# A change to a kernel

A Trainium2 kernel in raw Bass. Each change is traced through the code before it is run; then its result is given, and at the end why.

## The inputs

The reference program's inputs, by name, type and shape:

~~~text
x: float32 [8, 256, 512]
ctx_2048: float32 [8, 256, 512]
g_xattn: float32 [2]
g_ffn: float32 [2]
L0_xattn_ssm_kernel: float32 [32, 512]
L0_xattn_D: float32 [32]
L0_ffn_router_w: float32 [8, 512]
L0_ffn_gate_w: float32 [8, 512, 352]
L0_ffn_up_w: float32 [8, 512, 352]
L0_ffn_down_w: float32 [8, 352, 512]
L0_ffn_s_gate_w: float32 [512, 704]
L0_ffn_s_gate_b: float32 [704]
L0_ffn_s_up_w: float32 [512, 704]
L0_ffn_s_up_b: float32 [704]
L0_ffn_s_down_w: float32 [704, 512]
L0_ffn_s_down_b: float32 [512]
L1_xattn_Wq: float32 [512, 512]
L1_xattn_Wg: float32 [512, 512]
L1_xattn_bg: float32 [512]
L1_xattn_Wkv: float32 [1024, 512]
L1_xattn_Wo: float32 [512, 512]
L1_ffn_gamma: float32 [512]
L1_ffn_beta: float32 [512]
L1_ffn_mu: float32 [512, 16, 128]
L1_ffn_scale: float32 [1]
L1_ffn_W1: float32 [16, 512, 128]
L1_ffn_b1: float32 [16, 128]
L1_ffn_W2: float32 [16, 128, 512]
L1_ffn_b2: float32 [16, 512]
~~~

## The kernel

This version passes the check below. Parts that the changes do not touch are left out, as marked.

~~~python
import itertools
from contextlib import ExitStack, contextmanager
import numpy as np
import concourse.bass as bass
from concourse import mybir
F32, F16, I32 = mybir.dt.float32, mybir.dt.float16, mybir.dt.int32
ACT = mybir.ActivationFunctionType
ALU = mybir.AluOpType
AX = mybir.AxisListType
P = 128
B, N, D = 8, 256, 512
T = B * N
TT = T // P
KD = D // P
CH = 4 * P
# ... lines 16 to 26 left out
    def sb(name, shape, dt=F32):
        return stack.enter_context(nc.sbuf_tensor(name, shape, dt))
# ... lines 29 to 33 left out
def mixed(a, b):
    at = [((i + 0.5) / len(a), 0, o) for i, o in enumerate(a)] + [((i + 0.5) / len(b), 1, o) for i, o in enumerate(b)]
# ... lines 36 to 38 left out
class LayerNorm:
    def __init__(self, sb, sem, name, tiles=4):
# ... lines 41 to 52 left out
    def tile(self, nc, rows, t):
        nc.vector.bn_stats(self.stats[:, t, :], rows[:, t, :]).then_inc(self.stats_done, 1)
# ... lines 55 to 57 left out
    def variance(self, nc, dve, c):
# ... lines 59 to 62 left out
        nc.vector.tensor_tensor(self.gap[:, :], even_mean, odd_mean, ALU.subtract).then_inc(self.parts_done, 1)
# ... lines 64 to 91 left out
def conv_stage(nc, k, x, ctx, ssm_reversed, ssm_d, g_xattn, g_ffn, ssm_split, x1, down, down_whole, down_tail):
    PAD = D + P
    with phase(nc) as st:
        sb, ps, sem = opener(nc, st)
        c_e, q_e = (sb(n, [P, STEPS, KD, 2, WRAP, B]) for n in ("c_e", "q_e"))
        rows = {"c": sb("c_rows", [P, B, D]), "q": sb("x_rows", [P, B, D])}
# ... lines 98 to 103 left out
        prod_hi, prod_lo = (sb(f"prod_{n}", [P, 2, KD, 2, B * PAIRS], F16) for n in ("hi", "lo"))
# ... lines 105 to 126 left out
        def part(n):
            e, m = divmod(n, 3)
            rows = P if m < 2 else I_MOE - 2 * P
# ... lines 130 to 159 left out
        def rows_at(a, s):
            return bass.AP(tensor=a.tensor, offset=a.offset + s * SSM_I * D, ap=[[D, SSM_I], [STEPS * SSM_I * D, 2 * B], [1, D]])
# ... lines 162 to 165 left out
        def _(sp):
            def load(t, g, u):
                for e in range(2):
                    src = (c_t if t == "c" else x_t)[g, e, :, u * 4:u * 4 + 4, :]
                    sp.dma_start(rows[t][e * 64:e * 64 + 64, u * 4:u * 4 + 4, :], src).then_inc(loaded[t][u], 16)
            def load_res(s):
                if s >= 2:
                    sp.wait_ge(added, s - 1)
                sp.dma_start(res[:, s % 2, :], rows_at(x, s)).then_inc(res_loaded[s % 2], 16)
            def store(s):
                sp.wait_ge(added, s + 1)
                sp.dma_start(rows_at(x1, s), gated[:, s % 2, :]).then_inc(stored[s % 2], 16)
# ... lines 178 to 208 left out
        def _(pool):
# ... lines 210 to 216 left out
            def rest_of_parts(s):
                for n in parts_of(s):
                    v, rows_, _, dst = part(n)
                    pool.wait_ge(part_hi, n + 1)
                    nc.gpsimd.tensor_tensor(part_q[0:rows_, v, 1, :], part_in[0:rows_, v, :], part_q[0:rows_, v, 0, :], ALU.subtract).then_inc(part_lo, 1)
# ... lines 222 to 225 left out
            for s in range(STEPS):
# ... lines 227 to 231 left out
                if s:
                    nc.gpsimd.tensor_tensor(prod_lo[:, u].rearrange("p k e r -> p (k e r)"), prod[:, u, :],
                                            prod_hi[:, u].rearrange("p k e r -> p (k e r)"), ALU.subtract).then_inc(lo_done, 1)
# ... lines 235 to 244 left out
        def _(act):
# ... lines 246 to 250 left out
            nc.scalar.activation(ssm_q[:, 0, :], ssm[:, :], ACT.Copy).then_inc(ssm_hi, 1)
# ... lines 252 to 259 left out
            def split(s):
# ... lines 261 to 264 left out
                nc.scalar.activation(prod_hi[:, u].rearrange("p k e r -> p (k e r)"), prod[:, u, :], ACT.Copy).then_inc(hi_done, 1)
            def split_parts(s):
                for n in parts_of(s):
# ... lines 268 to 271 left out
                    nc.scalar.activation(part_q[0:rows_, v, 0, :], part_in[0:rows_, v, :], ACT.Copy).then_inc(part_hi, 1)
# ... lines 273 to 299 left out
        def _(dve):
# ... lines 301 to 303 left out
            nc.vector.tensor_tensor(ssm_q[:, 1, :], ssm[:, :], ssm_q[:, 0, :], ALU.subtract).then_inc(ssm_lo, 1)
# ... lines 305 to 359 left out
            def normalise(n):
                g, u = divmod(n, 2)
                half = rows["q"][:, u * 4:u * 4 + 4, :]
                dve.wait_ge(loaded["q"][u], (g + 1) * 32)
                for t in range(4):
                    ln.tile(nc, half, t)
                ln.variance(nc, dve, n)
            def scale(n):
                half = rows["q"][:, n % 2 * 4:n % 2 * 4 + 4, :]
# ... lines 369 to 371 left out
                for t in range(4):
                    nc.vector.tensor_scalar(blocks(xn[:, t, :]), flipped(half[:, t, :]), ln.mean[:, t:t + 1], ln.rstd[:, t:t + 1],
                                            ALU.subtract, ALU.mult).then_inc(normed, 1)
# ... lines 375 to 377 left out
            nc.vector.tensor_tensor(prod_lo[:, 0].rearrange("p k e r -> p (k e r)"), prod[:, 0, :],
                                    prod_hi[:, 0].rearrange("p k e r -> p (k e r)"), ALU.subtract).then_inc(lo_done, 1)
# ... lines 380 to 401 left out
        def _(pe):
            pe.wait_ge(ident_ready, 1)
            def turn(unit):
# ... lines 405 to 410 left out
                for half in range(2):
                    for b in range(KD):
                        row = rows["c"][:, 2 * n + half, :] if t == "c" else xn[:, 2 * (n % 2) + half, :]
                        last = nc.tensor.transpose(ring[:, bank(unit), half, b * P:(b + 1) * P], row[:, b * P:(b + 1) * P], k.ident[:, :])
                last.then_inc(turned[t], 1)
            def convolve(s, m):
# ... lines 417 to 421 left out
                for e in range(2):
                    out = ring[:, bank(unit)].rearrange("p h c -> p (h c)")[:, D + (e - 1) * B * PAIRS:D + e * B * PAIRS]
                    for n in range(m + 1):
                        t = D - P - (m - n) * P
                        w_hi, w_lo = (toep[:, u, e, q, t:t + P] for q in range(2))
                        hi, lo = (a[:, s % 2, n, e, :] for a in (prod_hi, prod_lo))
                        nc.tensor.matmul(out, w_hi, hi, start=(n == 0), stop=False)
                        nc.tensor.matmul(out, w_hi, lo, start=False, stop=False)
                        last = nc.tensor.matmul(out, w_lo, hi, start=False, stop=(n == m))
# ... lines 431 to 441 left out
            for unit in units:
                if unit[0] != "conv":
                    turn(unit)
                    continue
# ... lines 446 to 451 left out
E, I_MOE = 8, 352
I_SH = 704
MK = -(-I_MOE // P)
SK = -(-I_SH // P)
TILES = (2 * T + E * (P - 1)) // P
SLOTS = TILES * P
def rows_of(width, m):
    return min(P, width - m * P)
# ... lines 460 to 465 stand in the diff
        ln = LayerNorm(sb, sem, "x1")
        home = w.down[:, :, :, :, :].rearrange("p q e m d -> p (q e m d)")
        taken = [0]
        def lent(n):
            taken[0] += n
# ... lines 471 to 484 stand in the diff
        stage = sb("stage", [P, 2, KD * I_MOE])
        gated = sb("silu_h", [P, 4, CH])
        silu, h = gated[:, 0:2, :], gated[:, 2:4, :]
        h_hi, h_lo = sb("h_hi", [P, SK, CH], F16), sb("h_lo", [P, SK, CH], F16)
# ... lines 489 to 495 left out
        before, ones = sb("before", [P, P], F16), sb("ones", [P, P], F16)
# ... lines 497 to 508 left out
        tr = ps("tr", [P, KD, CH])
        gu = ps("gu", [P, 2, 2, CH])
        rank, total, listing = tr[:, 3, 0:TT * E], tr[:, 3, TT * E:TT * E + E], gu[:, 0, 0, 0:TILES]
        small_loaded = sem("small_loaded")
        stage_loaded = [sem(f"stage_loaded{u}") for u in range(2)]
        up_loaded = [sem(f"up_loaded{u}") for u in range(2)]
# ... lines 515 to 521 left out
        gu_done, silu_done, h_done = sem("gu_done"), sem("silu_done"), sem("h_done")
        h_hi_done, h_lo_done = sem("h_hi_done"), sem("h_lo_done")
        down_done, bias_added, out_done, out_stored = sem("down_done"), sem("bias_added"), sem("out_done"), w.x1s_stored
        consts_made, before_zeroed, chain = sem("consts_made"), sem("before_zeroed"), sem("route_chain")
        e2_done, picked_done, ranked = sem("e2_done"), sem("picked_done"), sem("ranked")
        gap_done, tokens_at, listed = sem("gap_done"), sem("tokens_at"), sem("listed")
        block = st.enter_context(nc.Block())
        x1_d, x1s_d, xn_d = (a.rearrange("(c k p) d -> p (c k) d", p=P, k=4) for a in (x1, x1s, xn_out))
# ... lines 530 to 552 stand in the diff
        def piece_ready(c, i):
            n = NP + c * 4 + i
            return piece_loaded(n)
        @block.sync
        def _(sp):
# ... lines 558 to 564 left out
            sp.dma_start(bd[:, :], s_down_b.partition_broadcast(P)).then_inc(small_loaded, 16)
            for dst, b in ((bg, s_gate_b), (bu, s_up_b)):
                sp.dma_start(dst[:, :], b).then_inc(small_loaded, 16)
            for n, piece in enumerate(pieces):
                if n == 4:
# ... lines 570 to 575 stand in the diff
                n = c * 4 + i
                src = (gate, up)[n % 2][n // 2].rearrange("(k p) i -> p k i", p=P)
                sem_, _ = piece_ready(c, i)
                sp.dma_start(stage[:, i % 2, :].rearrange("p (k i) -> p k i", k=KD), src).then_inc(sem_, 16)
# ... lines 580 to 584 left out
            for c in range(NCH):
# ... lines 586 to 593 left out
                if c < LAST:
# ... lines 595 to 597 left out
                    sp.wait_ge(gu_done, (c + 1) * SK)
# ... lines 599 to 606 left out
        def _(act):
            ln.root(nc, act, 0)
            def split_turned(c):
                for b in range(KD):
                    act.wait_ge(turned, c * KD + (b + 1))
                    nc.scalar.activation(xt_hi[:, b, :], tr[:, b, :], ACT.Copy).then_inc(xt_hi_done, 1)
            def load_down(q, first_e, end_e):
                e_ = slice(first_e, end_e)
                act.dma_start(w.down[:, q, e_, 0:2, :].rearrange("p e m d -> p e (m d)"), down_whole[:, q, e_, :]).then_inc(w.down_loaded, 16)
                act.dma_start(w.down[0:ETAIL, q, e_, 2, :], down_tail[:, q, e_, :]).then_inc(w.down_loaded, 16)
            for n, piece in enumerate(pieces):
                if n == 2:
                    split_turned(0)
                act.wait_ge(*piece_loaded(n))
                nc.scalar.activation(piece[0], staged(piece, n), ACT.Copy).then_inc(sw_hi, 1)
            def split_piece(c, i):
                act.wait_ge(*piece_ready(c, i))
                nc.scalar.activation(expert_weights(c * 4 + i)[0], stage[:, i % 2, :], ACT.Copy).then_inc(ew_hi, 1)
            def split_rows(c, t):
                if not t and c:
                    act.wait_ge(xn_stored, c * 16)
                    act.wait_ge(xq_turned, (c - 1) * 4 * 16)
                act.wait_ge(normed, c * 4 + t + 1)
# ... lines 630 to 646 stand in the diff
                if c < LAST:
                    ln.root(nc, act, c + 1)
                    for t in range(4):
                        split_rows(c + 1, t)
            act.wait_ge(xn_stored, NCH * 16)
            act.wait_ge(gu_done, NCH * SK)
# ... lines 653 to 658 left out
        def _(pool):
# ... lines 660 to 667 left out
            nc.gpsimd.iota(edges_i, pattern=[[P, TILES + 1]], base=0, channel_multiplier=0)
            nc.gpsimd.iota(row_i, pattern=[[1, P]], base=-P, channel_multiplier=0)
            pool.wait_ge(before_zeroed, 1)
            nc.gpsimd.affine_select(out=before[:, :], in_=before[:, :], compare_op=ALU.is_gt, fill=0.0,
# ... lines 672 to 680 stand in the diff
                        nc.gpsimd.tensor_tensor(lo, stage[:, m % 2, :], hi, ALU.subtract).then_inc(ew_lo, 1)
        @block.vector
        def _(dve):
            V = nc.vector
# ... lines 685 to 690 left out
            def normalise(c, u):
# ... lines 692 to 700 left out
                for t in range(4):
                    V.tensor_scalar(xn[:, t, :], rows_[:, t, :], ln.mean[:, t:t + 1], ln.rstd[:, t:t + 1],
                                    ALU.subtract, ALU.mult).then_inc(normed, 1)
# ... lines 704 to 707 left out
            V.tensor_tensor(rw_lo[:, :, :], rw[:, :, :], rw_hi[:, :, :], ALU.subtract).then_inc(sw_lo, 1)
            def rest_of_turned(c):
                for b in range(KD):
                    dve.wait_ge(xt_hi_done, c * KD + (b + 1))
                    V.tensor_tensor(xt_lo[:, b, :], tr[:, b, :], xt_hi[:, b, :], ALU.subtract).then_inc(xt_lo_done, 1)
            for n, piece in enumerate(pieces):
# ... lines 714 to 716 left out
                V.tensor_tensor(piece[1], staged(piece, n), piece[0], ALU.subtract).then_inc(sw_lo, 1)
# ... lines 718 to 721 left out
            def choose():
# ... lines 723 to 734 left out
                V.tensor_tensor(gap[:, :], best[1][:, :], best[0][:, :], ALU.subtract).then_inc(gap_done, 1)
            def lay_out():
# ... lines 737 to 741 left out
                then(V.tensor_tensor(start[:, :], tiles_to[:, :], tiles_of[:, :], ALU.subtract),
# ... lines 743 to 753 left out
            def places():
# ... lines 755 to 757 left out
                then(V.tensor_reduce(behind_count[:, :], behind[:, :, :], AX.X, ALU.add),
                     V.tensor_tensor(in_tile[:, :, 0:TILES], behind[:, :, 0:TILES], behind[:, :, 1:TILES + 1], ALU.subtract))
# ... lines 760 to 770 left out
            def rest_of_rows(c, t):
                dve.wait_ge(xq_hi_done, c * 4 + t + 1)
                V.tensor_tensor(xq[:, t, 1, :], xn[:, t, :], xq[:, t, 0, :], ALU.subtract).then_inc(xq_lo_done, 1)
            def add_out(c, t):
# ... lines 775 to 780 left out
                V.tensor_tensor(summed[:, :], tr[:, t, :], bd[:, :], ALU.add).then_inc(bias_added, 1)
                dve.wait_ge(bias_added, n + 1)
                V.scalar_tensor_tensor(x_in[u][:, t, :], summed[:, :], k.tanh_gates[:, 2:3], x_in[u][:, t, :],
                                       ALU.mult, ALU.add).then_inc(out_done, 1)
            for c in range(NCH):
# ... lines 786 to 796 stand in the diff
                    if c == LAST:
                        if m == 0:
                            dve.wait_ge(logits_read, NCH)
                            choose()
# ... lines 801 to 811 left out
            dve.wait_ge(h_lo_done, NCH * SK)
# ... lines 813 to 822 left out
        def _(pe):
            for c in range(NCH):
                for b in range(KD if c == 0 else 0):
                    for t in range(4):
                        if b == 0:
                            pe.wait_ge(normed, t + 1)
# ... lines 829 to 839 stand in the diff
                            if m == 0 and o == 0 and c == 0:
# ... lines 841 to 849 stand in the diff
                            pe.wait_ge(bias_added, (c - 1) * 4 + 1)
                        for t in range(4):
                            tok = slice(t * P, (t + 1) * P)
                            for b in range(KD):
                                for q, (x_, r_) in enumerate(((xt_hi, rw_hi), (xt_hi, rw_lo), (xt_lo, rw_hi))):
                                    last = nc.tensor.matmul(tr[:, 0, t * E:(t + 1) * E], x_[:, b, tok], r_[:, b, :],
# ... lines 856 to 867 left out
                if c == 0:
                    pe.wait_ge(sw_lo, NP + 2)
                for t in range(4):
                    tok = slice(t * P, (t + 1) * P)
                    if c:
                        pe.wait_ge(bias_added, (c - 1) * 4 + t + 1)
# ... lines 874 to 885 stand in the diff
                pe.wait_ge(tokens_at, c + 1)
                last = nc.tensor.matmul(listing, token_at[:, c, :], in_tile[:, c, 0:TILES], start=(c == 0), stop=(c == C - 1))
            last.then_inc(listed, 1)
def expert_phase(nc, k, w, xn, y_out, mu, mu_split, ctx, xw, xw_split):
    U = 3
    assert TILES % U == 0
    MT = MK - 1
    TAIL = I_MOE - MT * P
    with phase(nc) as st:
        sb, ps, sem = opener(nc, st)
        rows = sb("e_rows", [P, U, 2 * D], F16)
# ... lines 897 to 900 left out
        silu, h = sb("e_silu", [P, U, I_MOE]), sb("e_h", [P, U, I_MOE])
        h_hi, h_lo = sb("e_h_hi", [P, U, MK, P], F16), sb("e_h_lo", [P, U, MK, P], F16)
# ... lines 903 to 913 left out
        MU = {n: sem(f"mu_{n}") for n in ("ones", "squared", "added", "summed", "rooted", "floored", "inverted", "spread", "scale", "scaled", "hi", "lo",
                                          "stored")}
        expanded, silu_done, h_done = sem("e_expanded"), sem("e_silu_done"), sem("e_h_done")
        h_turned, h_hi_done, h_lo_done = sem("e_h_turned"), sem("e_h_hi_done"), sem("e_h_lo_done")
# ... lines 918 to 920 left out
        assert FIRST + PERIOD * (NJ - 1) + 11 < TILES + 3
# ... lines 922 to 933 left out
        def _(pool):
            def background(n):
# ... lines 936 to 941 left out
                for j, c in ((quarter_at(n, 14 + c // 2), c) for c in range(KD)):
                    if j is not None:
                        pool.wait_ge(MU["hi"], j * KD + c + 1)
                        nc.gpsimd.tensor_tensor(mu_q[:, 1, c, :], mu_in[:, j % 2, c, :], mu_q[:, 0, c, :], ALU.subtract).then_inc(MU["lo"], 1)
# ... lines 946 to 953 left out
            for n in range(TILES):
                if n >= U:
                    pool.wait_ge(turned[n % U], n // U * 16)
                nc.gpsimd.indirect_dma_start(rows[:, n % U, :], None, xn,
                                             bass.IndirectOffsetOnAxis(ap=k.slot_token[:, n:n + 1], axis=0)
# ... lines 959 to 963 left out
        def _(pe):
            def step(n, rounds, r, early, late):
                if early >= 1 and late <= 1:
# ... lines 967 to 971 left out
                    for dst, hi, lo in ((gate_ps, w.gate_hi, w.gate_lo), (up_ps, w.up_hi, w.up_lo)):
                        out = dst[:, b, 0:I_MOE]
                        for c in range(KD):
                            x_hi, x_lo = (xt[:, u, q * KD + c, :] for q in range(2))
                            w_hi, w_lo = (a[:, bass.ds(expert, 1), c, :].rearrange("p o i -> p (o i)") for a in (hi, lo))
# ... lines 977 to 980 left out
                if early >= 2 and late <= 2:
                    u = (r - 2) % U
                    pe.wait_ge(h_done, n - 1)
                    if early >= 3:
                        pe.wait_ge(h_lo_done, (n - 2) * 2)
                    for q in range(MK):
                        i_ = slice(q * P, min((q + 1) * P, I_MOE))
                        last = nc.tensor.transpose(h_turn[0:i_.stop - i_.start, q, :], h[:, u, i_], k.ident[:, :])
                    last.then_inc(h_turned, 1)
                if early >= 3:
                    u, b = (r - 3) % U, (r - 3) % 2
                    expert = nc.tensor.value_load(k.tile_expert[0:1, bass.ds(n - 3, 1)], min_val=0, max_val=E - 1)
                    pe.wait_ge(h_lo_done, (n - 2) * 2)
# ... lines 994 to 997 left out
                    for q in range(MK):
                        n_ = min(P, I_MOE - q * P)
                        a_hi, a_lo = (a[0:n_, u, q, :] for a in (h_hi, h_lo))
# ... lines 1001 to 1023 left out
        def _(act):
# ... lines 1025 to 1035 left out
            def step(n, rounds, r, early, late):
                if early >= 1 and late <= 1:
                    act.wait_ge(expanded, n)
                    nc.scalar.activation(silu[:, (r - 1) % U, :], gate_ps[:, (r - 1) % 2, 0:I_MOE], ACT.Silu).then_inc(silu_done, 1)
                if early >= 2 and late <= 2:
# ... lines 1041 to 1043 left out
                    for rows_, blocks in parts:
                        nc.scalar.activation(h_hi[rows_, (r - 2) % U, blocks, :], h_turn[rows_, blocks, :], ACT.Copy).then_inc(h_hi_done, 1)
            def background(n):
                i = part_at(n)
                if i is not None:
# ... lines 1049 to 1052 left out
                    nc.scalar.activation(part_q[:, v, 0, :], part_in[:, v, :], ACT.Copy).then_inc(part_hi, 1)
# ... lines 1054 to 1068 left out
                if j is not None:
                    act.wait_ge(MU["spread"], j + 1)
                    act.wait_ge(MU["scaled"], j * KD)
                    nc.scalar.activation(mu_scale[:, :], mu_ps[:, :], ACT.Copy).then_inc(MU["scale"], 1)
                for j, c in ((quarter_at(n, 9 + c // 2), c) for c in range(KD)):
                    if j is not None:
# ... lines 1075 to 1077 left out
                        nc.scalar.activation(mu_q[:, 0, c, :], mu_in[:, j % 2, c, :], ACT.Copy).then_inc(MU["hi"], 1)
# ... lines 1079 to 1083 left out
        def _(dve):
            def step(n, rounds, r, early, late):
                if early >= 1 and late <= 1:
                    dve.wait_ge(silu_done, n)
# ... lines 1088 to 1091 left out
                if early >= 2 and late <= 2:
                    dve.wait_ge(h_hi_done, (n - 1) * 2)
                    for rows_, blocks in parts:
                        nc.vector.tensor_tensor(h_lo[rows_, (r - 2) % U, blocks, :], h_turn[rows_, blocks, :],
                                                h_hi[rows_, (r - 2) % U, blocks, :], ALU.subtract).then_inc(h_lo_done, 1)
# ... lines 1097 to 1102 left out
            def background(n):
                i = part_at(n)
                if i is not None:
                    v = i % PART_BUFS
                    dve.wait_ge(part_hi, i + 1)
                    nc.vector.tensor_tensor(part_q[:, v, 1, :], part_in[:, v, :], part_q[:, v, 0, :], ALU.subtract).then_inc(part_lo, 1)
# ... lines 1109 to 1117 left out
        def _(sp):
# ... lines 1119 to 1124 left out
            def store_mu(j, c):
                sp.wait_ge(MU["hi"], j * KD + c + 1)
                sp.wait_ge(MU["lo"], j * KD + c + 1)
# ... lines 1128 to 1136 left out
            for n in range(TILES):
# ... lines 1138 to 1144 left out
                sp.dma_start_transpose(xt[:, u], rows[:, u, :]).then_inc(turned[u], 16)
# ... lines 1146 to 1161 left out
def xattn_phase(nc, k, x1s, y_rows, ctx, xw_split, bg_cols, x3, w1, w1_split, w2, w2_split, gamma, beta, scale):
    with phase(nc) as st:
        sb, ps, sem = opener(nc, st)
        X_BUFS = 3
# ... lines 1166 to 1168 left out
        bg = sb("a_bg", [P, KD])
# ... lines 1170 to 1175 left out
        ct = tuple(sb(f"a_ct_{q}", [P, KD, CH], F16) for q in ("hi", "lo"))
        xt = tuple(sb(f"a_xt_{q}", [P, KD, CH], F16) for q in ("hi", "lo"))
# ... lines 1178 to 1182 left out
        gate = sb("a_gate", [P, KD, CH])
# ... lines 1184 to 1234 left out
        READ = {"TC": (c_lo, 4), "TX": (x_lo, 4), "K": (feat_done, 8), "Q": (feat_done, 8), "V": (v_lo_done, 4), "G": (gate_exp, 4),
# ... lines 1236 to 1238 left out
        for at in schedule:
# ... lines 1240 to 1250 left out
        def _(sp):
# ... lines 1252 to 1259 left out
            sp.dma_start(bg[:, :], bg_cols).then_inc(small_loaded, 16)
# ... lines 1261 to 1286 left out
        def _(pool):
# ... lines 1288 to 1309 left out
            def step(c, op, n, bank):
                if op == "P":
                    v = n % PART_BUFS
                    pool.wait_ge(part_hi, n + 1)
                    nc.gpsimd.tensor_tensor(part_q[:, v, 1, :], part_in[:, v, :], part_q[:, v, 0, :], ALU.subtract).then_inc(part_lo, 1)
                if op == "KF":
                    pool.wait_ge(feat_hi, c * 8 + n + 1)
                    nc.gpsimd.tensor_tensor(k_lo[:, n, :], feat[:, n % 2, :], k_hi[:, n, :], ALU.subtract).then_inc(feat_lo, 1)
                    if c < NCH - 1:
                        gather(c + 1, n)
                if op == "QF":
                    pool.wait_ge(feat_hi, c * 8 + n + 5)
                    nc.gpsimd.tensor_tensor(q_lo[:, n, :], feat[:, n % 2, :], q_hi[:, n, :], ALU.subtract).then_inc(feat_lo, 1)
# ... lines 1323 to 1330 left out
                if op == "AT":
                    b, m = divmod(n, KD)
                    pool.wait_ge(a_hi_done, c * 8 + n + 1)
                    nc.gpsimd.tensor_tensor(a_lo[:, m, b * N:(b + 1) * N], weighted[:, n % 2, :], a_hi[:, m, b * N:(b + 1) * N],
                                            ALU.subtract).then_inc(a_lo_done, 1)
            run(step)
        @block.scalar
        def _(act):
# ... lines 1339 to 1351 left out
            def step(c, op, n, bank):
                if op == "P":
# ... lines 1354 to 1357 left out
                    A(part_q[:, v, 0, :], part_in[:, v, :], ACT.Copy).then_inc(part_hi, 1)
# ... lines 1359 to 1362 left out
                if op == "TC":
# ... lines 1364 to 1366 left out
                    A(ct[0][:, :, n * P:(n + 1) * P], ring[:, bank, :].rearrange("p (k i) -> p k i", i=P), ACT.Copy).then_inc(c_hi, 1)
                if op == "TX":
# ... lines 1369 to 1371 left out
                    A(xt[0][:, :, n * P:(n + 1) * P], ring[:, bank, :].rearrange("p (k i) -> p k i", i=P), ACT.Copy).then_inc(x_hi, 1)
# ... lines 1373 to 1427 left out
        def _(dve):
# ... lines 1429 to 1438 left out
            def step(c, op, n, bank):
                if op == "CB":
                    u, at = c % X_BUFS, c * 4 + n
# ... lines 1442 to 1490 left out
                if op in ("TC", "TX"):
                    hi_done, lo_done, dst = (c_hi, c_lo, ct) if op == "TC" else (x_hi, x_lo, xt)
                    tok = slice(n * P, (n + 1) * P)
# ... lines 1494 to 1512 left out
                if op == "SM":
                    b, half = divmod(n, 2)
# ... lines 1515 to 1525 left out
                if op == "AT":
                    b, m = divmod(n, KD)
                    at = c * 8 + n
# ... lines 1529 to 1549 left out
        def _(pe):
# ... lines 1551 to 1559 left out
            def step(c, op, n, bank):
# ... lines 1561 to 1585 left out
                if op == "SM":
                    b, half = divmod(n, 2)
# ... lines 1588 to 1618 left out
JE = D // SLOTS2
L2_EPS = 1e-12
BIAS_ROWS = 64 + EXPERTS2
def soft_moe_phase(nc, k, w, x3, mu_split, w1_split, b1, w2_split, b2, out):
    with phase(nc) as st:
        sb, ps, sem = opener(nc, st)
# ... lines 1625 to 1632 left out
        xt = tuple(sb(f"s_xt_{q}", [P, KD, N], F16) for q in ("hi", "lo"))
# ... lines 1634 to 1645 left out
        xw = tuple(sb(f"s_xw_{q}", [P, 2, ES], F16) for q in ("hi", "lo"))
        h32 = sb("s_h32", [P, D])
        hp = tuple(sb(f"s_h_{q}", [P, 2, D], F16) for q in ("hi", "lo"))
        G_BUFS = 3
        g = tuple(sb(f"s_g_{q}", [P, G_BUFS, D], F16) for q in ("hi", "lo"))
# ... lines 1651 to 1659 left out
        S = {**ah.S, **{n: sem(f"s_{n}") for n in names}}
# ... lines 1661 to 1683 left out
        def one(op, n, nxt=1):
# ... lines 1685 to 1698 left out
        before = (ops("X", 0, 2, 1) + ops("L", 0, 4, 1) + N1a + late("L", 4) + N1b + late("L", 5) + N2a + late("L", 6)
                  + N2b + one("B2", 0) + late("L", 7) + late("Z", 0) + N3a + late("Z", 1) + N3b + softmax_in(0) + late("Z", 2) + softmax_in(1) + late("Z", 3)
                  + softmax_in(2) + E(0) + late("Z", 4) + softmax_in(3) + E(1) + late("Z", 5) + softmax_in(4)
                  + E(2) + late("Z", 6) + softmax_in(5) + E(3) + late("Z", 7) + softmax_in(6) + softmax_in(7) + softmax_in(8) + softmax_in(9) + softmax_in(10))
# ... lines 1703 to 1710 left out
        last = [op for op in body if not op[0]]
        READ = {"X": ("xt_lo", 2), "L": ("lg_out", 2 * NJ), "D": ("dt_exp", TURNS),
# ... lines 1713 to 1731 left out
        taken = sum(op in READ for _, op, _ in before)
# ... lines 1733 to 1735 left out
        tail_ops, _ = placed(without_norm, loop_carry)
        last_ops, _ = placed(last, loop_carry)
# ... lines 1738 to 1805 left out
        def _(pool):
            def step(b, op, n, bank, prev):
# ... lines 1808 to 1814 left out
                if op == "HH":
                    pool.wait_ge(S["h_hi"], count(b, NJ, n))
                    nc.gpsimd.tensor_tensor(hp[1][:, n % 2, :], h32[:, :], hp[0][:, n % 2, :], ALU.subtract).then_inc(S["h_lo"], 1)
# ... lines 1818 to 1821 left out
        def _(act):
            A = nc.scalar.activation
            def step(b, op, n, bank, prev):
                if op == "B2":
                    act.wait_ge(S["zeroed"], 2)
                    act.wait_ge(S["b2_loaded"], 16)
                    A(b2q[0:EXPERTS2, :], b2s[:, :], ACT.Copy).then_inc(S["b2_hi"], 1)
                    A(b2q[32:32 + EXPERTS2, :], b2s[:, :], ACT.Copy).then_inc(S["b2_hi"], 1)
# ... lines 1830 to 1843 left out
                if op == "X":
# ... lines 1845 to 1847 left out
                    A(xt[0][:, :, n * P:(n + 1) * P], ring[:, bank, :].rearrange("p (k i) -> p k i", i=P), ACT.Copy).then_inc(S["xt_hi"], 1)
                if op == "L":
# ... lines 1850 to 1855 left out
                    A(lg[:, t, j * D:(j + 1) * D], ring[:, bank, :], ACT.Copy, scale=rs[:, t:t + 1]).then_inc(S["lg_out"], 1)
# ... lines 1857 to 1864 left out
                if op == "U":
                    act.wait_ge(S["dt_exp"], count(b, TURNS, n))
                    staging_free(act, ed_in, b, n)
                    A(dq[:, n % Q_BUFS, 0, :], dt[:, n % 2, :, :].rearrange("p e i -> p (e i)"), ACT.Copy).then_inc(S["ed_hi"], 1)
                if op == "E":
# ... lines 1870 to 1872 left out
                    A(lg[:, t, j * D:(j + 1) * D], lg[:, t, j * D:(j + 1) * D], ACT.Exp, bias=low[:, t:t + 1]).then_inc(S["e_done"], 1)
                if op == "T":
# ... lines 1875 to 1877 left out
                    A(eq[:, n % Q_BUFS, 0, :], lg[:, t, j * D:(j + 1) * D], ACT.Copy).then_inc(S["et_hi"], 1)
                if op == "Z":
# ... lines 1880 to 1883 left out
                    A(xw[0][:, t, j * D:(j + 1) * D], ring[:, bank, :], ACT.Copy).then_inc(S["xw_hi"], 1)
# ... lines 1885 to 1887 left out
                if op == "G":
# ... lines 1889 to 1891 left out
                    A(g[0][:, n % G_BUFS, :], ring[:, bank, :], ACT.Copy).then_inc(S["g_hi"], 1)
# ... lines 1893 to 1895 left out
        def _(dve):
            V = nc.vector
            def step(b, op, n, bank, prev):
                if op == "B2":
                    dve.wait_ge(S["b2_hi"], 1)
                    V.tensor_tensor(b2q[64:BIAS_ROWS, :], b2s[:, :], b2q[0:EXPERTS2, :], ALU.subtract).then_inc(S["b2_lo"], 1)
# ... lines 1902 to 1930 left out
                if op == "X":
                    dve.wait_ge(S["xt_hi"], count(b, 2, n))
                    tok = slice(n * P, (n + 1) * P)
                    V.tensor_tensor(xt[1][:, :, tok], ring[:, bank, :].rearrange("p (k i) -> p k i", i=P), xt[0][:, :, tok], ALU.subtract
                                    ).then_inc(S["xt_lo"], 1)
# ... lines 1936 to 1966 left out
                if op == "B":
# ... lines 1968 to 1981 left out
                    V.tensor_tensor(part_q[32:32 + EXPERTS2, :, :], turned, part_q[0:EXPERTS2, :, :], ALU.subtract).then_inc(S["part_lo"], 1)
                if op == "T":
                    j, t = divmod(n, 2)
                    dve.wait_ge(S["et_hi"], count(b, 2 * NJ, n))
                    V.tensor_tensor(eq[:, n % Q_BUFS, 1, :], lg[:, t, j * D:(j + 1) * D], eq[:, n % Q_BUFS, 0, :], ALU.subtract).then_inc(S["et_lo"], 1)
# ... lines 1987 to 1991 left out
                if op in ("H", "He"):
# ... lines 1993 to 1996 left out
                    if later(b) or n:
                        dve.wait_ge(S["h_lo"], b * NJ + n)
# ... lines 1999 to 2003 left out
                if op == "HH":
# ... lines 2005 to 2007 left out
                    V.tensor_copy(hp[0][:, n % 2, :], h32[:, :]).then_inc(S["h_hi"], 1)
                if op == "G":
                    dve.wait_ge(S["g_hi"], count(b, TURNS, n))
                    V.tensor_tensor(g[1][:, n % G_BUFS, :], ring[:, bank, :], g[0][:, n % G_BUFS, :], ALU.subtract).then_inc(S["g_lo"], 1)
# ... lines 2012 to 2020 left out
        def _(pe):
# ... lines 2022 to 2026 left out
            def step(b, op, n, bank, prev):
# ... lines 2028 to 2035 left out
                if op == "L":
# ... lines 2037 to 2039 left out
                    pe.wait_ge(S["xt_lo"], count(b, 2, t))
                    tok = slice(t * P, (t + 1) * P)
# ... lines 2042 to 2045 left out
                if op == "D":
                    pe.wait_ge(S["lg_out"], count(b, 2 * NJ, 2 * (n // 2) + 1))
                    for e in range(2):
                        for t in range(2):
                            at = (e * 2 + t) * P
# ... lines 2051 to 2059 left out
                if op == "Z":
# ... lines 2061 to 2063 left out
                    pe.wait_ge(S["xt_lo"], count(b, 2, t))
                    tok = slice(t * P, (t + 1) * P)
                    for c in range(KD):
                        last_ = three(ring[:, bank, :], [a[:, c, tok] for a in xt],
                                      [w.w1[:, j, q, c, :] for q in range(2)], c == 0, c == KD - 1)
                    last_.then_inc(S["z_done"], 1)
                if op in ("H", "Hp"):
# ... lines 2071 to 2073 left out
                    for e in range(JE):
                        s, at = slice(e * SLOTS2, (e + 1) * SLOTS2), (n * JE + e) * SLOTS2
                        for t in range(2):
                            last_ = three(ring[:, bank, s], [ed[:, 2 * n + e // 2, q, e % 2, t, :] for q in range(2)], [a[:, t, at:at + HID2] for a in xw],
                                          t == 0, t == 1)
                    last_.then_inc(S["h_done"], 1)
                if op == "G":
                    pe.wait_ge(S["h_lo"], b * NJ + n // 2 + 1)
# ... lines 2082 to 2088 left out
                if op == "C":
# ... lines 2090 to 2100 left out
                    for t in range(2):
                        at = n % 2 * N + t * P
                        last_ = three(acc[:, t, :], [a[:, n // 2 % G_BUFS, at:at + P] for a in g], [w.w2[:, n // JE, q, n % JE, :] for q in range(2)],
# ... lines 2104 to 2116 left out
        self.S = {n: sem(f"s_{n}") for n in ("small", "x_loaded", "x1_done", "x_affine", "x_gamma", "xln_done", "squared",
                                             "l2_done", "l2_floored", "l2_inverted", "rs_done")}
def transformer(nc, a, out):
    F, X = "L0_ffn_", "L1_xattn_"
# ... lines 2121 to 2128 left out
    with ExitStack() as whole:
        sb, _, _ = opener(nc, whole)
# ... lines 2131 to 2133 left out
        sb, _, sem = opener(nc, whole)
        k.ahead = RowsAhead(sb, sem)
        down_whole, down_tail = scratch("down_whole", (P, 2, E, 2 * D), F16), scratch("down_tail", (I_MOE - 2 * P, 2, E, D), F16)
        conv_stage(nc, k, a["x"], a["ctx_2048"], a["ssm_reversed"], a["L0_xattn_D"], a["g_xattn"], a["g_ffn"],
                   scratch("ssm_split", (SSM_H // 2, 2, 2, D + P), F16), x1.rearrange("(b n) d -> b n d", n=N),
                   a[F + "down_w"], down_whole, down_tail)
        with ExitStack() as routed:
            sb, _, _ = opener(nc, routed)
            k.slots, k.mix = sb("slots", [P, 2, TT], I32), sb("mix", [P, 2, TT])
            with ExitStack() as st:
# ... lines 2144 to 2152 left out
                shared_phase(nc, k, w, x1, xn, x1s, a["router_t"], a[F + "gate_w"], a[F + "up_w"], down_whole, down_tail, a[F + "s_gate_w"],
                             a["s_gate_b_cols"], a[F + "s_up_w"], a["s_up_b_cols"], a[F + "s_down_w"], a[F + "s_down_b"])
# ... lines 2155 to 2158 left out
        with ExitStack() as st:
# ... lines 2160 to 2162 left out
            F = "L1_ffn_"
            soft_moe_phase(nc, k, w, x3, mu_split, w1_split,
                           a[F + "b1"], w2_split, a[F + "b2"], out)
def columns(bias):
    blocks = -(-bias.shape[0] // P)
    filled = np.zeros(blocks * P, bias.dtype)
    filled[:bias.shape[0]] = bias
    return np.ascontiguousarray(filled.reshape(blocks, P).T)
def kernel(**inputs):
# ... lines 2172 to 2174 left out
    turned = lambda m: np.ascontiguousarray(m.T)
    ssm = a.pop("L0_xattn_ssm_kernel")
    a["ssm_reversed"] = np.zeros((ssm.shape[0], D + P), ssm.dtype)
    a["ssm_reversed"][:, :D] = ssm[:, ::-1]
    a["router_t"] = turned(a.pop("L0_ffn_router_w"))
    for new, old in (("wq_t", "Wq"), ("wg_t", "Wg"), ("wkv_t", "Wkv"), ("wo_t", "Wo")):
# ... lines 2181 to 2186 stand in the diff
    for name, value in a.items():
        value = np.ascontiguousarray(value)
        arrays[f"in_{name}"] = value
        args[name] = nc.dram_tensor(f"in_{name}", value.shape, mybir.dt.from_np(value.dtype), kind="ExternalInput").ap()
# ... lines 2191 to 2194 left out
~~~

## The check

Each version is built for the chip and then run in the instruction-level simulator with its race detector on. The run must end, and the outputs must be finite and agree with the reference within bounds. A version can fail by a data race, a semaphore race, a deadlock, NaN or inf, wrong values, a read of memory that it has not written, or a refusal by the build. The simulator fills memory that was never written with NaN and refuses most reads of bytes that still belong to an earlier tile.

## Change 1, to the kernel above

~~~diff
--- before.py
+++ after.py
@@ -460,6 +460,11 @@
 def shared_phase(nc, k, w, x1, xn_out, x1s, router_t, gate, up, down_whole, down_tail, s_gate, s_gate_b, s_up, s_up_b, s_down, s_down_b):
     C = 2 * TT
     LAST = NCH - 1
+    WHOLE = I_SH // P * P
+    assert 2 * (I_SH - WHOLE) == P
+    LOW, HIGH = slice(0, P // 2), slice(P // 2, P)
+    def rows_at(m):
+        return slice(0, P) if m < SK - 1 else HIGH
     ETAIL = I_MOE - 2 * P
     with phase(nc) as st:
         sb, ps, sem = opener(nc, st)
@@ -471,14 +476,15 @@
             return home[:, taken[0] - n:taken[0]]
         x_first = lent(2 * 4 * D).bitcast(F32).rearrange("p (t d) -> p t d", t=4)
         taken[0] = 6656
-        sg_hi, sg_lo = (lent(KD * I_SH).rearrange("p (k i) -> p k i", k=KD) for _ in range(2))
+        sg_hi, sg_lo = (lent(KD * WHOLE).rearrange("p (k i) -> p k i", k=KD) for _ in range(2))
+        taken[0] = 6656 + 2 * KD * I_SH
         xt = lent(2 * KD * CH).rearrange("p (k i) -> p k i", k=2 * KD)
         xt_hi, xt_lo = xt[:, 0:KD, :], xt[:, KD:2 * KD, :]
         xn = lent(2 * 4 * D).bitcast(F32).rearrange("p (t d) -> p t d", t=4)
         xq = lent(4 * 2 * D).rearrange("p (t q d) -> p t q d", t=4, q=2)
         assert taken[0] == home.shape[1]
         x_in = [x_first, w.x1_in[:, :, :]]
-        su_hi, su_lo = sb("su_hi", [P, KD, I_SH], F16), sb("su_lo", [P, KD, I_SH], F16)
+        su_hi, su_lo = sb("su_hi", [P, KD, P + WHOLE], F16), sb("su_lo", [P, KD, P + WHOLE], F16)
         sd_hi, sd_lo = sb("sd_hi", [P, SK, D], F16), sb("sd_lo", [P, SK, D], F16)
         rw, rw_hi, rw_lo = sb("rw", [P, KD, E]), sb("rw_hi", [P, KD, E], F16), sb("rw_lo", [P, KD, E], F16)
         bg, bu, bd = sb("bg", [P, SK]), sb("bu", [P, SK]), sb("bd", [P, D])
@@ -530,23 +536,24 @@
         pieces = []
         for hi, lo, m in ((sg_hi, sg_lo, s_gate), (su_hi, su_lo, s_up)):
             for b in range(0, KD, 2):
-                pieces.append((hi[:, b:b + 2, :], lo[:, b:b + 2, :], m[b * P:(b + 2) * P, :].rearrange("(k p) n -> p k n", p=P), P))
+                pieces.append((hi[:, b:b + 2, :], lo[:, b:b + 2, :], m[b * P:(b + 2) * P, :].rearrange("(k p) n -> p k n", p=P), slice(0, P)))
         whole = I_SH // P
         for b in range(0, whole, 2):
             e = min(b + 2, whole)
-            pieces.append((sd_hi[:, b:e, :], sd_lo[:, b:e, :], s_down[b * P:e * P, :].rearrange("(k p) n -> p k n", p=P), P))
+            pieces.append((sd_hi[:, b:e, :], sd_lo[:, b:e, :], s_down[b * P:e * P, :].rearrange("(k p) n -> p k n", p=P), slice(0, P)))
         rest_rows = I_SH - whole * P
-        pieces.append((sd_hi[0:rest_rows, whole:SK, :], sd_lo[0:rest_rows, whole:SK, :],
-                       s_down[whole * P:I_SH, :].rearrange("(k p) n -> p k n", k=1), rest_rows))
+        tail_rows = slice(0, P)
+        pieces.append((sd_hi[tail_rows, whole:SK, :], sd_lo[tail_rows, whole:SK, :],
+                       s_down[whole * P:I_SH, :].rearrange("(k p) n -> p k n", k=1), tail_rows))
         NP = len(pieces)
         assert NP % 2 == 0
         def staged(piece, n):
             hi, _, _, rows = piece
             k_, cols = hi.shape[1], hi.shape[2]
             home_ = {2: gated[:, :, :].rearrange("p a i -> p (a i)"), 3: xq.rearrange("p t q d -> p (t q d)").bitcast(F32)}.get(n, stage[:, n % 2, :])
-            return home_[0:rows, 0:k_ * cols].rearrange("p (k n) -> p k n", n=cols)
+            return home_[rows, 0:k_ * cols].rearrange("p (k n) -> p k n", n=cols)
         def piece_loaded(n):
-            return (up_loaded[n % 2], 16) if n in (2, 3) else (stage_loaded[n % 2], (n // 2 + (n < 2)) * 16)
+            return (up_loaded[n % 2], 16) if n in (2, 3) else (stage_loaded[n % 2], (n // 2 + (n < 2) + (n >= NP - 1 and n % 2)) * 16)
         def expert_weights(n):
             e, q = divmod(n, 2)
             return tuple(a[:, e:e + 1, :, :].rearrange("p o k i -> p (o k i)") for a in ((w.gate_hi, w.gate_lo), (w.up_hi, w.up_lo))[q])
@@ -570,6 +577,10 @@
                     load_x(0, 0)
                 if n >= 4:
                     sp.wait_ge(sw_lo, n - 1 if n < 6 else n + 1)
+                if n == NP - 1:
+                    for half in (LOW, HIGH):
+                        sp.dma_start(staged(piece, n)[half], piece[2]).then_inc(piece_loaded(n)[0], 16)
+                    continue
                 sp.dma_start(staged(piece, n), piece[2]).then_inc(piece_loaded(n)[0], 16)
             sp.wait_ge(sw_lo, NP + 2)
             def load_piece(c, i):
@@ -630,17 +641,18 @@
                 nc.scalar.activation(xq[:, t, 0, :], xn[:, t, :], ACT.Copy).then_inc(xq_hi_done, 1)
             for c in range(NCH):
                 for m in range(SK):
-                    r, u, n = rows_of(I_SH, m), m % 2, c * SK + m
+                    r, u, n = rows_at(m), m % 2, c * SK + m
+                    g = slice(0, r.stop - r.start)
                     act.wait_ge(gu_done, n + 1)
                     if n >= 2:
                         act.wait_ge(h_done, n - 1)
-                    nc.scalar.activation(silu[0:r, u, :], gu[0:r, u, 0, :], ACT.Silu, bias=bg[0:r, m:m + 1]).then_inc(silu_done, 1)
+                    nc.scalar.activation(silu[r, u, :], gu[g, u, 0, :], ACT.Silu, bias=bg[g, m:m + 1]).then_inc(silu_done, 1)
                     if m < 4:
                         split_piece(c, m)
                         if c == 0:
                             split_rows(0, m)
                     act.wait_ge(h_done, n + 1)
-                    nc.scalar.activation(h_hi[0:r, m, :], h[0:r, u, :], ACT.Copy).then_inc(h_hi_done, 1)
+                    nc.scalar.activation(h_hi[r, m, :], h[r, u, :], ACT.Copy).then_inc(h_hi_done, 1)
                     if c == LAST and m == 0:
                         act.wait_ge(out_stored, LAST * 16)
                         load_down(0, 0, E // 2)
@@ -672,9 +684,11 @@
                                     base=0, pattern=[[1, P]], channel_multiplier=-1).then_inc(consts_made, 1)
             for c in range(NCH):
                 for m in range(SK):
-                    r, u, n = rows_of(I_SH, m), m % 2, c * SK + m
+                    r, u, n = rows_at(m), m % 2, c * SK + m
                     pool.wait_ge(h_hi_done, n + 1)
-                    nc.gpsimd.tensor_tensor(h_lo[0:r, m, :], h[0:r, u, :], h_hi[0:r, m, :], ALU.subtract).then_inc(h_lo_done, 1)
+                    if n and m in (0, SK - 1):
+                        pool.wait_ge(h_lo_done, n)
+                    nc.gpsimd.tensor_tensor((h_lo[:, m, :] if m < SK - 1 else h_hi[LOW, m, :]), h[r, u, :], h_hi[r, m, :], ALU.subtract).then_inc(h_lo_done, 1)
                     if m < 4:
                         hi, lo = expert_weights(c * 4 + m)
                         pool.wait_ge(ew_hi, c * 4 + m + 1)
@@ -786,11 +800,11 @@
                 dve.wait_ge(routed, c + 1)
                 V.tensor_copy(k.logits[:, c * 4:c * 4 + 4, :], tr[:, 0, 0:4 * E].rearrange("p (t e) -> p t e", e=E)).then_inc(logits_read, 1)
                 for m in range(SK):
-                    r, v, n = rows_of(I_SH, m), m % 2, c * SK + m
+                    r, v, n = rows_at(m), m % 2, c * SK + m
                     dve.wait_ge(silu_done, n + 1)
                     if n >= 2:
                         dve.wait_ge(h_lo_done, n - 1)
-                    V.scalar_tensor_tensor(h[0:r, v, :], gu[0:r, v, 1, :], bu[0:r, m:m + 1], silu[0:r, v, :],
+                    V.scalar_tensor_tensor(h[r, v, :], gu[r, v, 1 if m < SK - 1 else 0, :], bu[r, m:m + 1], silu[r, v, :],
                                            ALU.add, ALU.mult).then_inc(h_done, 1)
                     if c == 0 and 1 <= m <= 4:
                         rest_of_rows(0, m - 1)
@@ -829,11 +843,13 @@
                         last = nc.tensor.transpose(tr[:, b, t * P:(t + 1) * P], xn[:, t, b * P:(b + 1) * P], k.ident[:, :])
                     last.then_inc(turned, 1)
                 for m in range(SK):
-                    r, v, n = rows_of(I_SH, m), m % 2, c * SK + m
-                    cols = slice(m * P, m * P + r)
+                    v, n = m % 2, c * SK + m
+                    gate_, up_ = (sg_hi, sg_lo, m * P), (su_hi, su_lo, P + m * P)
+                    both = (su_hi, su_lo, 0)
                     if n >= 2:
                         pe.wait_ge(h_done, n - 1)
-                    for o, (hi, lo) in enumerate(((sg_hi, sg_lo), (su_hi, su_lo))):
+                    for o, (hi, lo, at) in enumerate((gate_, up_) if m < SK - 1 else (both,)):
+                        cols = slice(at, at + P)
                         if c == 0 and m == 0:
                             pe.wait_ge(sw_lo, 2 + (o + 1) * (KD // 2))
                         for b in range(KD):
@@ -841,9 +857,9 @@
                                 pe.wait_ge(xt_lo_done, b + 1)
                             if m == 0 and o == 0 and c and b == 0:
                                 pe.wait_ge(xq_turned, c * 4 * 16)
-                            nc.tensor.matmul(gu[0:r, v, o, :], hi[:, b, cols], xt_hi[:, b, :], start=(b == 0), stop=False)
-                            nc.tensor.matmul(gu[0:r, v, o, :], hi[:, b, cols], xt_lo[:, b, :], start=False, stop=False)
-                            last = nc.tensor.matmul(gu[0:r, v, o, :], lo[:, b, cols], xt_hi[:, b, :], start=False, stop=(b == KD - 1))
+                            nc.tensor.matmul(gu[:, v, o, :], hi[:, b, cols], xt_hi[:, b, :], start=(b == 0), stop=False)
+                            nc.tensor.matmul(gu[:, v, o, :], hi[:, b, cols], xt_lo[:, b, :], start=False, stop=False)
+                            last = nc.tensor.matmul(gu[:, v, o, :], lo[:, b, cols], xt_hi[:, b, :], start=False, stop=(b == KD - 1))
                     last.then_inc(gu_done, 1)
                     if m == 0:
                         if c:
@@ -874,12 +890,13 @@
                     if c == LAST and t == 3:
                         pe.wait_ge(tokens_at, 1)
                     for m in range(SK):
-                        r = rows_of(I_SH, m)
+                        r = rows_at(m)
                         if t == 0:
                             pe.wait_ge(h_lo_done, c * SK + (m + 1))
-                        nc.tensor.matmul(tr[:, t, :], h_hi[0:r, m, tok], sd_hi[0:r, m, :], start=(m == 0), stop=False)
-                        nc.tensor.matmul(tr[:, t, :], h_hi[0:r, m, tok], sd_lo[0:r, m, :], start=False, stop=False)
-                        last = nc.tensor.matmul(tr[:, t, :], h_lo[0:r, m, tok], sd_hi[0:r, m, :], start=False, stop=(m == SK - 1))
+                        nc.tensor.matmul(tr[:, t, :], h_hi[:, m, tok], sd_hi[:, m, :], start=(m == 0), stop=False)
+                        last = nc.tensor.matmul(tr[:, t, :], h_hi[r, m, tok], sd_lo[r, m, :], start=False, stop=(m == SK - 1))
+                        if m < SK - 1:
+                            nc.tensor.matmul(tr[:, t, :], h_lo[:, m, tok], sd_hi[:, m, :], start=False, stop=False)
                     last.then_inc(down_done, 1)
             pe.wait_ge(h_done, NCH * SK)
             for c in range(C):
@@ -2181,6 +2198,11 @@
         a[new] = turned(a.pop("L1_xattn_" + old))
     for new, old in (("s_gate_b_cols", "L0_ffn_s_gate_b"), ("s_up_b_cols", "L0_ffn_s_up_b"), ("bg_cols", "L1_xattn_bg")):
         a[new] = columns(a.pop(old))
+    F, whole = "L0_ffn_s_", I_SH // P * P
+    gate, up = a[F + "gate_w"], a[F + "up_w"]
+    a[F + "gate_w"] = gate[:, :whole]
+    a[F + "up_w"] = np.concatenate([gate[:, whole:], up[:, whole:], up[:, :whole]], axis=1)
+    a["s_up_b_cols"][P // 2:, SK - 1] = a["s_up_b_cols"][:P // 2, SK - 1]
     a["L1_ffn_mu"] = a["L1_ffn_mu"].reshape(D, ES)
     nc = bacc.Bacc("TRN2", target_bir_lowering=False, num_devices=1, dynamic_dma_scratch_size=4096)
     arrays, args = {}, {}
~~~

### Trace

1. Hunks in order.
- a. New WHOLE = 640, LOW = 0:64, HIGH = 64:128; rows_at(m) is 0:128 for m < 5, HIGH for m = 5 (SK = 6).
- b. sg_hi/sg_lo shrink to KD*640; `taken[0]` reset so xt, xn, xq stay in place.
- c. su_hi/su_lo grow from 704 to 768 columns.
- d. pieces carry a slice; the sd tail piece covers partitions 0:128; piece_loaded gains a term.
- e. SP: the last piece is loaded by two DMAs (LOW, HIGH) on stage_loaded[1].
- f. ACT: Silu writes silu[r], reads gu[g], bg[g]; h_hi[r].
- g. POOL: new wait on h_lo_done; for m = 5 the low part goes to h_hi[LOW, 5].
- h. DVE: h[r] from gu[r, v, 0] for m = 5.
- i. PE: one merged gate/up group for m = 5; all outputs 128 partitions.
- j. PE down: reordered products, two for m = 5.
- k. Host: columns of gate_w, up_w rearranged; s_up bias copied into the upper half.

2. Layout of home (b). sg takes 6656..11776 (2*4*640 = 5120). Reset to 6656 + 5632 = 12288 as before; then 4096 each for xt, xn, xq gives 24576 = 2*8*3*512. The assert holds.

3. Space and staging (c). Growth is 2*4*64*2 = 1024 bytes per partition; the total cannot be formed from the printed lines. Pieces: 0,1 sg; 2,3 su; 4,5,6 sd whole (b = 0,2,4); 7 tail; NP = 8. Do the wider su pieces fit? Each needs 2*768 = 1536 fp32. Piece 2 lives in gated, 4*512 = 2048; piece 3 in xq, 4096 fp16 = 2048 fp32. Pieces 0,1 need 1280 of stage's 1408. All fit. Source shapes: gate_w is [512, 640], up_w is 64+64+640 = 768 columns, matching su.

4. Counts on stage_loaded[1] (d, e). Formula for n = 1: (0+1+0)*16 = 16. n = 5: 32. n = 7: (3+0+1)*16 = 64; DMAs so far: pieces 1, 5 and two for 7, total 64. For even n, `n >= NP - 1 and n % 2` is 0 or False: n = 6 gives 48, n = 8 gives 64 (pieces 0, 4, 6, 8). Expert pieces: n = 9 gives (4+1)*16 = 80, the fifth DMA; n = 11 gives 96. Can the wait for 32 at piece 5 be met by piece 7's increments? `sp.wait_ge(sw_lo, n + 1)` = 8 precedes them. The PE wait `2 + (o + 1) * (KD // 2)` (4, then 6) and the final NP + 2 = 10 imply two sw_lo increments ahead of the pieces, so 8 is the subtract of piece 5, which follows ACT's copy after its wait for 32. The lines placing those two increments are partly left out. The only wait on the pair is for 64, which needs both complete; the Trainium skill, "DMA: Bandwidth & Descriptors", warns that partial counts of shared semaphores say nothing, and no wait for 48 on this semaphore exists.

5. Tail piece. staged is stage[0:128, 1, 0:512] as [128, 1, 512]; `[half]` gives [64, 1, 512], matching piece[2] of [64, 1, 512]. The two DMAs write disjoint partitions. ACT and DVE then fill sd_hi[:, 5], sd_lo[:, 5] on all 128 partitions with rows 640:704 twice. Every byte read was written.

6. Merged group (i). For m < 5 gate columns are m*128.. within 640; up columns are 128 + m*128, last 640:768, which hold up[:, m*128:]. For m = 5 columns 0:128 of su are gate tail then up tail, so gu[0:64, 1, 0] is gate and gu[64:128, 1, 0] is up. `start=(b == 0)` opens the bank. Is the bank free? `pe.wait_ge(h_done, n - 1)` covers DVE's read at n-2, and DVE waited silu_done first. gu_done still rises once per m. su is complete at sw_lo 6, waited at c = 0, m = 0, o = 1.

7. ACT and DVE at m = 5 (f, h). ACT reads gu[0:64, 1, 0] and bg[0:64, 5] (gate bias 640:704), and writes silu[64:128, 1]. Input and output start on different partitions, 0 and 64. The Trainium skill does not say that ACT refuses this; the printed `A(b2q[32:32 + EXPERTS2, :], b2s[:, :], ACT.Copy)` shows an offset output building. A 64-partition access starting at 64 stays a residual build risk. DVE reads gu[64:128, 1, 0], bu[64:128, 5], silu[64:128], all from partition 64, so its SBUF inputs share a start; one PSUM input only. Both engines now read one bank; `dve.wait_ge(silu_done, n + 1)` orders them. The host line copies rows 0:64 of column 5 to 64:128, so bu[64+i, 5] is up bias 640+i. ACT's overwrite of silu slot 1 waits h_done n-1.

8. POOL (g). At m = 5 inputs h[64:128, 1], h_hi[64:128, 5] share a start; output h_hi[0:64, 5] starts at 0. The partition offset on GpSimd is unconfirmed: the Trainium skill, "GPSIMD Engine Reference", gives each core its own 16 partitions and names no refusal. It also warns that consecutive Pool instructions are no barrier between cores; the added `pool.wait_ge(h_lo_done, n)` at m = 5 waits for m = 4 (n = 5 needs 5) and at m = 0 for the previous m = 5 (n = 6 needs 6). Both values are reached by earlier POOL instructions, so no cycle forms. Input and output partitions are disjoint.

9. Write after read on h_hi[LOW, 5]. PE reads it in the down matmuls of chunk c-1. POOL's write at n = 11 waits h_hi_done 12, behind h_done 12, silu_done 12, gu_done 12. gu_done 12 sits on a matmul issued after chunk 0's down matmuls, and the Trainium skill, "PSUM — Partial Sum Buffer", states matmuls complete in program order. The chain closes it, and also ACT's write of h_hi[HIGH, 5]. DVE's rewrite of h slot v waits h_lo_done n-1, covering POOL's read at n-2.

10. Down product (j). For m < 5: hi*hi, hi*lo, lo*hi, all three present. For m = 5 the first matmul contracts 128 partitions: LOW gives lo*sd_hi, HIGH gives hi*sd_hi, since sd_hi holds the tail twice. The second uses h_hi[64:128, 5], sd_lo[64:128, 5], both starting at 64: hi*sd_lo. Three terms again. `pe.wait_ge(h_lo_done, c * SK + 6)` covers both halves, as POOL waited h_hi_done. h_lo[:, 5] is never read now. `last` is the final matmul, with stop, and carries down_done. The 64-row matmul follows a full-array matmul into the same bank; the collision warning concerns different row tiles of one tiling mode, and here only one 64-row tile writes the bank. Its neighbour after is the next t's bank.

11. Weighing. Counts, shapes, ordering and arithmetic all agree; no certain fault is found. Possible ones, by order met: a build refusal of the POOL partition offset, of the row tile at 64, or for 1 KiB more SBUF; then a bank complaint on that row tile. The riskiest new access is POOL's write to h_hi[LOW, 5], ordered by `pool.wait_ge(h_hi_done, n + 1)` and read after `pe.wait_ge(h_lo_done, ...)`. The version is expected to pass.

Verdict before the run: it passes the check (chance of passing: 70 in 100).

### Result

The version passed the check. It also gave the right result on a Trainium2 chip.

## Why change 1 passed

A near version failed with a data race:

~~~text
RaceCondition: Serialization hazard (Pool instruction with Q7 core 4 reading SBUF partitions 64-79 then Pool instruction with Q7 core 0 reading SBUF partitions 64-79): the earlier instruction is Pool instruction #114 and engine Pool is only synchronized with Pool instructions through #112 when the current instruction issues; two Q7 cores both reading, or both writing, the same 16 SBUF partitions at the same time can corrupt data and hang the Pool engine (seen on trn2 hardware). Make the Pool engine wait for the earlier instruction's completion before it issues the current one.
Earlier instruction:
[cut]
~~~

From that version to this one:

~~~diff
--- before.py
+++ after.py
@@ -687,4 +687,6 @@
                     r, u, n = rows_at(m), m % 2, c * SK + m
                     pool.wait_ge(h_hi_done, n + 1)
+                    if n and m in (0, SK - 1):
+                        pool.wait_ge(h_lo_done, n)
                     nc.gpsimd.tensor_tensor((h_lo[:, m, :] if m < SK - 1 else h_hi[LOW, m, :]), h[r, u, :], h_hi[r, m, :], ALU.subtract).then_inc(h_lo_done, 1)
                     if m < 4:
~~~

The weakest place is the Pool subtract for m = 5. It reads `h[r, u, :]` and `h_hi[r, m, :]` on partitions 64:128 and writes `h_hi[LOW, m, :]` on 0:64, while its neighbours on the engine span 0:128.

The deciding rule comes from the message: two Q7 cores reading, or writing, the same 16 partitions at once is a hazard, seen on trn2. Cores count from the operand's start partition, so partitions 64-79 fall to core 4 in a full-width instruction and to core 0 in the m = 5 one. The near version's message names exactly that order, core 4 then core 0, likely the m = 4 and m = 5 subtracts at n = 4 and n = 5. In the original kernel these subtracts all started at partition 0, so each core kept its partitions.

`pool.wait_ge(h_lo_done, n)` closes it. At n = 5 it needs 5, the increment of the m = 4 subtract. At n = 6 it needs 6, the m = 5 subtract's, which guards the reverse order (not run separately). The expert subtracts under `if m < 4` come no later than m = 3, before the awaited instruction. The Trainium skill, "GPSIMD Engine Reference", states that consecutive Pool instructions are no barrier between cores, but describes only a read after another core's write.

The trace in hindsight. Step 8 decided it: it found `pool.wait_ge(h_lo_done, n)` and counted 5 at n = 5 and 6 at n = 6, though it tied the wait to the general no-barrier warning and did not name the read-against-read hazard between core 4 and core 0. Step 4 inferred the two early `sw_lo` increments from partly left-out lines, and step 3 had no space total. The pass, with the right result on a chip, settles the open doubts: the ScalarE and Pool partition offsets, the 64-row matmul at partition 64 and the extra 1024 bytes of SBUF were all accepted.

To carry over. When a change gives a Pool compute instruction an operand that starts at a different partition than its neighbours' operands, count the Q7 cores from each operand's start.
